# Gated recurrent layer, fp8 FFN, bidirectional state-space mixer, top-2 experts

A Trainium2 kernel in raw Bass, and a series of changes to it. Each change is traced through the code, then its result is given.

Each of the five engines runs its own instruction stream, and only hand-counted semaphores order them. At start-up VectorE and GpSimd normalise batch 0 and round the FFN weights to fp8 values in `kq`, and VectorE and ScalarE prepare the mixer weights. Layer 0 transposes the normalised rows, forms the gates in PSUM, runs the recurrence as a scan, and quantises the activations through `xq16`, `xqs`, `magic`, `xqr` and `xq`. A loop from 1 to `B` overlaps the mixer of one batch with layer 0 of the next, so its semaphore targets are mostly a multiple of the batch index plus a constant. After the last mixer the routed tokens pass through the experts in tiles of 128, and `combine` adds the weighted results to `x_all`.

## The inputs

The reference program's inputs, by name, type and shape:

~~~text
L0_attn_x: float32 [8, 512, 128]
L0_attn_W_f: float32 [128, 128]
L0_attn_b_f: float32 [128]
L0_attn_W_i: float32 [128, 128]
L0_attn_b_i: float32 [128]
L0_attn_W_h: float32 [128, 128]
L0_attn_b_h: float32 [128]
L0_ffn_kernel: bfloat16 [128, 128]
L0_ffn_input_scale: float32 [1]
L0_ffn_kernel_scale: float32 [1]
L0_ffn_bias: bfloat16 [128]
L1_attn_in_proj_w: float32 [1032, 128]
L1_attn_conv_w: float32 [768, 1, 4]
L1_attn_conv_b: float32 [768]
L1_attn_dt_bias: float32 [4]
L1_attn_A_log: float32 [4]
L1_attn_D: float32 [4]
L1_attn_fc_D_w: float32 [4, 256]
L1_attn_norm_w: float32 [256]
L1_attn_out_proj_w: float32 [128, 256]
L1_ffn_gate_w: float32 [128, 8]
L1_ffn_w1: float32 [8, 128, 256]
L1_ffn_w2: float32 [8, 256, 128]
L1_ffn_w3: float32 [8, 128, 256]
~~~

## The kernel

This version passes the check below. Parts that the changes do not touch are left out, as marked.

~~~python
from contextlib import ExitStack
import numpy as np
import concourse.bass as bass
from concourse import mybir
P = 128
B, S, D = 8, 512, 128
NT = S // P
TILES = B * NT
HEADS, HDIM = 4, 64
INNER = HEADS * HDIM
CT = INNER // P
CONV = INNER + 4 * P
TAPS = 4
E, F = 8, 256
TOP = 2
SLOT_TILES = (B * S * TOP + E * (P - 1)) // P + 1
REGION = B * S // P + 1
IDLE = E * REGION
EPS = 1e-5
CLAMP = 40.0
FP8_MIN = 2.0 ** -6
FP8_MAGIC = 1.5 * 2.0 ** 20
STEPS = 2 * NT
PAY = D + 4
DEEP = 8
F32, F32R = mybir.dt.float32, mybir.dt.float32r
BF16, U32, I32 = mybir.dt.bfloat16, mybir.dt.uint32, mybir.dt.int32
ALU, ACT, AX = mybir.AluOpType, mybir.ActivationFunctionType, mybir.AxisListType
XA, XB, BF_, CF_, BB_, CB_ = range(6)
CONV_ORDER = [XA, XB, BF_, BB_, CF_, CB_]
IDENT, AFTER, BEFORE, UPTO, FROM, ONES = range(6)
def shape_constants():
    k = np.arange(P)[:, None]
    j = np.arange(P)[None, :]
    return np.stack([k == j, k > j, k < j, k <= j, k >= j, k + j >= 0], 1).astype(np.float32)
PICKED, RANKED, ROUTED = 14, 16, 23
PLAN_PADS, PLANNED = 9, 21
EX_LAST = (SLOT_TILES - 1) // DEEP * DEEP
def unit(u):
    d, k = u % 2, u // 2
    return d, (k if d == 0 else NT - 1 - k), k
def build(nc, x, w_gates, b_gates, w_fp8, s_in, s_w, b_fp8, w_inT, conv_w, conv_b, dt_bias, a_log, d_skip,
          w_fd, norm_w, w_outT, gate_w, w13, w2, consts, iotas, token_ids, spare_ids, slots_d, pairs_d, out):
    with ExitStack() as ctx:
        def sb(name, shape, dt=F32):
            return ctx.enter_context(nc.sbuf_tensor(name, shape, dt))
        def sem(name):
            return ctx.enter_context(nc.semaphore(name))
        bank = [ctx.enter_context(nc.psum_tensor(f"bank{i}", [P, 512], F32)) for i in range(8)]
        conv_ps = bank[0:2]
        seg_ps = bank[2]
        gram_ps = bank[3]
        y_ps = bank[3:5]
        state_ps = bank[5]
        tm_ps = [bank[5], bank[2], bank[3], bank[4]]
        l0a_ps, l0b_ps = bank[6], bank[7]
        x_all = sb("x_all", [P, TILES, D])
        logits = sb("logits", [P, TILES, E])
        cst = sb("cst", [P, 6, P])
        ident, ones = cst[:, IDENT, :], cst[:, ONES, :]
        wg = sb("wg", [P, 3, P])
        bg = sb("bg", [P, 3])
        kq = sb("kq", [P, P], BF16)
        kraw = sb("kraw", [P, P], BF16)
        b8 = sb("b8", [P, 1], BF16)
        scales = sb("scales", [P, 2])
        iscale = sb("iscale", [P, 2])
        sprod = sb("sprod", [P, 1])
        w_in = sb("w_in", [P, INNER + CONV + 2 * HEADS])
        wc_hi = sb("wc_hi", [P, TAPS, CONV], F32R)
        wc_lo = sb("wc_lo", [P, TAPS, CONV], F32R)
        wz_hi = sb("wz_hi", [P, INNER], F32R)
        wz_lo = sb("wz_lo", [P, INNER], F32R)
        cb = sb("cb", [P, 6])
        dtb = sb("dtb", [P, 2 * HEADS])
        a_neg = sb("a_neg", [P, 2 * HEADS])
        dcol = sb("dcol", [P, CT])
        wfd = sb("wfd", [P, CT, INNER])
        nw = sb("nw", [P, CT])
        wout = sb("wout", [P, CT, D])
        gate = sb("gate", [P, E])
        zero16 = sb("zero16", [P, 512], BF16)
        half_neg = sb("half_neg", [P, NT])
        eps = sb("eps", [P, NT])
        carrier = sb("carrier", [P, 1])
        carrier_p = sb("carrier_p", [P, 1])
        st = sb("st", [P, NT, 6])
        mv = sb("mv", [P, NT, 2])
        vpe = sb("vpe", [P, NT])
# ... lines 90 to 97 left out
        hT = sb("hT", [P, S])
        xq16 = sb("xq16", [P, S], BF16)
        xqs = sb("xqs", [P, S])
        magic = sb("magic", [P, S])
        xqr = sb("xqr", [P, S])
        xq = sb("xq", [P, S], BF16)
# ... lines 104 to 145 left out
        posf = sb("posf", [P, TOP, NT])
        slot = sb("slot", [P, TOP, NT], U32)
        best = sb("best", [P, TOP, TILES])
        weight = sb("weight", [P, TOP, TILES])
# ... lines 150 to 152 left out
        need = sb("need", [P, E])
        upto_e = sb("upto_e", [P, E])
        base = sb("base", [P, E])
        pad_at = sb("pad_at", [P, E])
        pad_slot = sb("pad_slot", [P, E], U32)
        begun, begun_base = (work[:, n * SLOT_TILES * E:(n + 1) * SLOT_TILES * E].rearrange("p (t e) -> p t e", e=E)
                             for n in range(2))
        tile_sum, tile_base, tile_at, tile_idle = (
            work[:, (2 * E + n) * SLOT_TILES:(2 * E + n + 1) * SLOT_TILES] for n in range(4))
        tile_rev = sb("tile_rev", [P, SLOT_TILES])
        tile_e = sb("tile_e", [P, SLOT_TILES], I32)
        tile_d = sb("tile_d", [P, SLOT_TILES], I32)
        spare = sb("spare", [P, PAY])
        xe = bc[:].rearrange("p g s -> p (g s)")[:, 0:DEEP * PAY].rearrange("p (n w) -> p n w", n=DEEP)
        xeT = xnT[:, 0:2 * P].rearrange("p (q t) -> p q t", q=2)
        to_row = sb("to_row", [P, DEEP, 1], U32)
        sg = seg[:].rearrange("p a h l -> p (a h l)")[:, 0:2 * F].rearrange("p (q f) -> p q f", q=2)
        hid = dec[:].rearrange("p a h l -> p (a h l)")[:, 0:2 * F].rearrange("p (q f) -> p q f", q=2)
        hidT = mm_[:].rearrange("p a h l -> p (a h l)")[:, 0:2 * F].rearrange("p (q f) -> p q f", q=2)
        ye = zs[:].rearrange("p a (c d) -> p (a c) d", d=D)
        pair = xdt[:].rearrange("p d c (a w) -> p (d c a) w", w=D).rearrange("p (q t k) w -> p q t k w", q=2, k=TOP)
        ld_x0, ld_x, ld_a, ld_b, out_st = sem("ld_x0"), sem("ld_x"), sem("ld_a"), sem("ld_b"), sem("out_st")
        prep_v, prep_p, prep_s, prep_m, uh_r, ul_r = (
            sem(n) for n in ("prep_v", "prep_p", "prep_s", "prep_m", "uh_r", "ul_r"))
        bst, bag, var_e, rs = sem("bst"), sem("bag"), sem("var_e"), sem("rs")
        xn_r, tr1, xnT_r, pre_mm, pre_r = sem("xn_r"), sem("tr1"), sem("xnT_r"), sem("pre_mm"), sem("pre_r")
        cl_r, ex_r, ln_r, sp_r, df_r = sem("cl_r"), sem("ex_r"), sem("ln_r"), sem("sp_r"), sem("df_r")
        lh_r, cd_r, ed_r, ld_r, spd_r, li_r, gt_r = (sem(n) for n in ("lh_r", "cd_r", "ed_r", "ld_r", "spd_r", "li_r", "gt_r"))
        g_r, v_r, h_r = sem("g_r"), sem("v_r"), sem("h_r")
        q_v, q_p, ffn_mm, y_r, yb_r, hs_r = (sem(n) for n in ("q_v", "q_p", "ffn_mm", "y_r", "yb_r", "hs_r"))
        trh, x1_r, xn2_r, tr2, uT_r, lg_mm, lg_r = (sem(n) for n in ("trh", "x1_r", "xn2_r", "tr2", "uT_r", "lg_mm", "lg_r"))
        dt_mm, dt_v, dt_s, ea_mm, ea_r = (sem(n) for n in ("dt_mm", "dt_v", "dt_s", "ea_mm", "ea_r"))
        cv_mm, cv_r, tm_mm, tm_r, g_mm, gm_r, fd_mm, sk_r, nb_r, xdt_r = (
            sem(n) for n in ("cv_mm", "cv_r", "tm_mm", "tm_r", "g_mm", "gm_r", "fd_mm", "sk_r", "nb_r", "xdt_r"))
        seg_r, seg_mm, dec_r, m_r, xdd_r, yd_mm, st_mm, stp_r, st_r, yo_r, yt_r, sh_mm = (
            sem(n) for n in ("seg_r", "seg_mm", "dec_r", "m_r", "xdd_r", "yd_mm", "st_mm", "stp_r", "st_r", "yo_r", "yt_r", "sh_mm"))
        nbs_r, ya_r, yg_r, sq_r, ms_mm, ms_r, rms_r, pj_mm, acc_r = (
            sem(n) for n in ("nbs_r", "ya_r", "yg_r", "sq_r", "ms_mm", "ms_r", "rms_r", "pj_mm", "acc_r"))
        ld_w, ld_t, idle_st, scattered, padded = (sem(n) for n in ("ld_w", "ld_t", "idle_st", "scattered", "padded"))
        pair_in = [sem(f"pair_in{q}") for q in range(2)]
        xe_in, y_out = ([sem(f"{n}{q}") for q in range(DEEP)] for n in ("xe_in", "y_out"))
        route, plan, gap_exp, rank_mm, total_mm, const_r = (
            sem(n) for n in ("route", "plan", "gap_exp", "rank_mm", "total_mm", "const_r"))
        xeT_mm, xeT_r, row_r, h_mm, sg_r, hid_r, hidT_mm, hidT_r, y_mm, ye_r = (
            sem(n) for n in ("xeT_mm", "xeT_r", "row_r", "h_mm", "sg_r", "hid_r", "hidT_mm", "hidT_r", "y_mm",
                             "ye_r"))
        carried = sem("carried")
        sum1, sum2, spare_r = sem("sum1"), sem("sum2"), sem("spare_r")
        per_batch = {1: [dt_mm, pj_mm, ea_mm, ea_r, ms_mm, ms_r, rms_r],
                     2: [dt_s, g_mm, gm_r, fd_mm, sk_r, nb_r, xdt_r, nbs_r, ya_r, yg_r, sq_r],
# ... lines 203 to 206 left out
        block = ctx.enter_context(nc.Block())
        loads_a = [(cst[:], consts), (wg[:], w_gates), (bg[:], b_gates), (kraw[:], w_fp8), (b8[:], b_fp8),
                   (scales[:, 0:1], s_in.partition_broadcast(P)), (scales[:, 1:2], s_w.partition_broadcast(P))]
        loads_b = [(w_in[:], w_inT), (taps, conv_w.partition_broadcast(P)), (cb[:], conv_b),
                   (dtb[:, 0:HEADS], dt_bias.partition_broadcast(P)), (dtb[:, HEADS:], dt_bias.partition_broadcast(P)),
# ... lines 212 to 214 left out
        def _(sp):
            def store(b):
                sp.wait_ge(sum2, NT * (b + 1))
                sp.dma_start(out[b].rearrange("(t p) d -> p t d", p=P),
                             x_all[:, NT * b:NT * b + NT, :]).then_inc(out_st, 16)
            def load_x(b, done):
                sp.dma_start(x_all[:, NT * b:NT * b + NT, :], x[b].rearrange("(t p) d -> p t d", p=P)).then_inc(done, 16)
# ... lines 222 to 226 left out
            for b in range(1, B):
                load_x(b, ld_x)
            sp.wait_ge(prep_m, 5)
            sp.dma_start(ws1[:], w13).then_inc(ld_w, 16)
            sp.dma_start(ws2[:], w2).then_inc(ld_w, 16)
# ... lines 232 to 267 left out
        def _(pe):
            def l0_transpose(b):
                pe.wait_ge(xn_r, 4 * b + 4)
                if not (isinstance(b, int) and b == 0):
                    pe.wait_ge(uh_r, b)
                for j in range(NT):
                    mm = nc.tensor.transpose(l0a_ps[:, j * P:(j + 1) * P], xn[:, j, :], ident)
# ... lines 275 to 283 left out
            def l0_ffn(b):
                pe.wait_ge(pre_r, 3 * b + 2)
                pe.wait_ge(q_p, 2 * b + 2)
                nc.tensor.matmul(l0a_ps[:], kq[:], xq[:], start=True, stop=True).then_inc(ffn_mm, 1)
# ... lines 288 to 315 left out
            def mx_conv(b, n):
# ... lines 317 to 321 left out
                if n == 0:
                    pe.wait_ge(uh_r, b)
                if n < 6:
                    cols = slice(CONV_ORDER[n] * P, (CONV_ORDER[n] + 1) * P)
# ... lines 326 to 331 left out
                for part, (w, u) in enumerate(((hi, uT_hi), (lo, uT_hi), (hi, uT_lo))):
                    if part == 2 and n == 0:
                        pe.wait_ge(ul_r, b)
                    for k, one in enumerate(w):
                        mm = nc.tensor.matmul(ps[:], one, u[:, first + k:first + k + S],
# ... lines 337 to 372 left out
            def mx_clear(b, ct):
                pe.wait_ge(cv_r, 8 * b + 7 + ct)
                nc.tensor.matmul(conv_ps[ct][:], zero16[:, 0:P], zero16[:], start=True, stop=False, skip_group_check=True)
# ... lines 376 to 409 left out
            def mx_shift(b, u):
                d, c, _ = unit(u)
                pe.wait_ge(yt_r, 8 * b + u + 1)
                lo = c * P + (1 if d == 0 else -1)
                first, last = max(lo, 0), min(lo + P, S)
                for ct in range(CT):
                    mm = nc.tensor.matmul(conv_ps[ct][:, first:last], yt[:, u % 2, ct * P:(ct + 1) * P],
# ... lines 417 to 434 left out
                def l0(f, *a):
                    if nxt is not None:
                        f(nxt, *a)
# ... lines 438 to 480 left out
            def mx_head(b):
                mx_dt(b)
                mx_conv(b, 0)
                mx_conv(b, 1)
            def layer0(b):
                l0_transpose(b)
                for g in range(3):
                    l0_gates(b, g)
                l0_ffn(b)
                l0_back(b)
                l0_u(b)
                l0_logits(b)
# ... lines 493 to 502 left out
            def route_totals():
                pe.wait_ge(route, ROUTED * B)
                nc.tensor.matmul(l0b_ps[:, 0:E], ones, cum[:], start=True, stop=True).then_inc(total_mm, 1)
            def ex_transpose(i, n, first):
                pe.wait_ge(xe_in[n], (i - n) // DEEP * 16 + 16)
                if not first:
                    pe.wait_ge(xeT_r, i - 1)
                nc.tensor.transpose(bank[n % 2][:, 0:P], xe[:, n, 0:D], ident).then_inc(xeT_mm, 1)
            def tile_experts(first, count=DEEP + 8):
                return nc.values_load_multi_w_load_instructions(
                    tile_e[0:1, bass.ds(first, count)], engines=[mybir.EngineType.PE], min_val=0, max_val=E - 1,
                    skip_runtime_bounds_check_because="it counts the experts that have begun, of E, less one; 0 has")[1]
# ... lines 515 to 537 left out
            def ex_step(i, n, e_hidden, e_out):
                known = isinstance(i, int)
                if not known or i + 1 < SLOT_TILES:
                    ex_transpose(i + 1, (n + 1) % DEEP, known and i < 1)
                if not known or 0 <= i - 2 < SLOT_TILES:
                    ex_hiddenT(i - 2, (n - 2) % DEEP, known and i - 2 < 2)
                if not known or i - 3 >= 0:
                    ex_out(i - 3, (n - 3) % DEEP, known and i - 3 < 2, e_out)
                if not known or i < SLOT_TILES:
                    ex_hidden(i, n, known and i < 2, e_hidden)
            def experts():
                pe.wait_ge(acc_r, NT * (B + 1))
                pe.wait_ge(yg_r, 2 * (B + 1))
                pe.wait_ge(ms_r, B + 1)
                pe.wait_ge(ld_w, 32)
                pe.wait_ge(plan, PLANNED)
                ex_transpose(0, 0, True)
                e = tile_experts(0)
                for i in range(DEEP + 1):
                    ex_step(i, i % DEEP, e[i], e[i - 3] if i >= 3 else None)
                with pe.Fori(1, EX_LAST // DEEP) as group:
                    e = tile_experts(group * DEEP - 4)
                    for n in range(1, DEEP + 1):
                        ex_step(group * DEEP + n, n % DEEP, e[4 + n], e[4 + n - 3])
                e = tile_experts(EX_LAST - 4, SLOT_TILES - EX_LAST + 4)
                for i in range(EX_LAST + 1, SLOT_TILES + 3):
                    at = i - EX_LAST + 4
                    ex_step(i, i % DEEP, e[at] if i < SLOT_TILES else None, e[at - 3])
            pe.wait_ge(ld_a, 16 * len(loads_a))
            pe.wait_ge(prep_v, 3)
            pe.wait_ge(prep_p, 5)
            layer0(0)
            pe.wait_ge(prep_m, 8)
            mx_head(1)
            with pe.Fori(1, B) as b:
                mixer(b, b)
            mixer(B, None)
            experts()
        @block.vector
        def _(v):
            def norm_stats(b, half):
                if half == 1:
                    v.wait_ge(x1_r, b + 1)
                    v.memset(carrier[:], 0.0)
                for j in range(NT):
                    v.bn_stats(st[:, j, :], x_all[:, bass.ds(b * NT + j, 1), :]).then_inc(bst, 1)
                if half == 1 or not (isinstance(b, int) and b == 0):
                    v.wait_ge(rs, 2 * b + half)
                v.wait_ge(bst, 8 * b + 4 * half + 4)
                v.memset(carrier[:], 0.0)
                for j in range(NT):
                    v.bn_aggr(mv[:, j, :], st[:, j, :]).then_inc(bag, 1)
            def norm_apply(b, half):
                v.wait_ge(rs, 2 * b + half + 1)
                if not (isinstance(b, int) and b == 0):
                    if half == 1:
                        v.wait_ge(tr2, b)
                        v.wait_ge(scattered, 16 * NT * TOP * b)
                    else:
                        v.wait_ge(tr1, b)
                for j in range(NT):
                    v.tensor_scalar(xn[:, j, :] if half == 0 else xr[:, j, 0:D], x_all[:, bass.ds(b * NT + j, 1), :].rearrange("p a d -> p (a d)"),
                                    mv[:, j, 0:1], rstd[:, j:j + 1],
                                    ALU.subtract, ALU.mult).then_inc((xn_r, xn2_r)[half], 1)
            def l0_clamps(b):
                v.wait_ge(pre_r, 3 * b + 2)
                v.tensor_scalar(cl[:, 0:2, :], pre[:, 0:2, :], CLAMP, None, ALU.min).then_inc(cl_r, 1)
                v.wait_ge(pre_r, 3 * b + 3)
                v.tensor_scalar(cl[:, 2, :], pre[:, 2, :], 0.0, None, ALU.min).then_inc(cl_r, 1)
            def l0_quantise(b):
                v.wait_ge(xnT_r, b + 1)
                if not (isinstance(b, int) and b == 0):
                    v.wait_ge(q_p, 2 * b)
                v.tensor_copy(xq16[:], xnT[:]).then_inc(q_v, 1)
                v.wait_ge(q_v, 4 * b + 1)
                v.tensor_scalar(xqs[:], xq16[:], iscale[:, 0:1], None, ALU.mult).then_inc(q_v, 1)
                v.wait_ge(q_v, 4 * b + 2)
                v.tensor_scalar(magic[:].bitcast(U32), xqs[:].bitcast(U32), 0x7F800000, None,
                                ALU.bitwise_and).then_inc(q_v, 1)
                v.wait_ge(q_v, 4 * b + 3)
                v.tensor_scalar(magic[:], magic[:], FP8_MIN, FP8_MAGIC, ALU.max, ALU.mult).then_inc(q_v, 1)
            def l0_softplus(b):
                v.wait_ge(ln_r, b + 1)
                v.tensor_tensor(ex[:, 0:2, :], pre[:, 0:2, :], ex[:, 0:2, :], ALU.max).then_inc(sp_r, 1)
                v.wait_ge(sp_r, b + 1)
                v.tensor_tensor(diff[:], ex[:, 0, :], ex[:, 1, :], ALU.subtract).then_inc(df_r, 1)
                v.wait_ge(df_r, b + 1)
                v.tensor_scalar(cld[:], diff[:], CLAMP, None, ALU.min).then_inc(cd_r, 1)
            def l0_gatelogs(b):
                v.wait_ge(ld_r, b + 1)
                v.tensor_tensor(lgt[:, 0, :], diff[:], cld[:], ALU.max).then_inc(spd_r, 1)
                v.wait_ge(spd_r, b + 1)
                v.tensor_tensor(lgt[:, 1, :], lgt[:, 0, :], diff[:], ALU.subtract).then_inc(li_r, 1)
            def l0_recur(b):
                v.wait_ge(gt_r, b + 1)
                v.scalar_tensor_tensor(val[:], pre[:, 2, :], 0.0, lgt[:, 2, :], ALU.max, ALU.add).then_inc(g_r, 1)
                v.wait_ge(g_r, b + 1)
                v.tensor_tensor(val[:], val[:], lgt[:, 1, :], ALU.mult).then_inc(v_r, 1)
                v.wait_ge(v_r, b + 1)
                v.tensor_tensor_scan(hT[:], lgt[:, 0, :], val[:], 1.0, ALU.mult, ALU.add).then_inc(h_r, 1)
                v.wait_ge(y_r, b + 1)
                v.tensor_scalar(y16b[:], y16[:], b8[:, 0:1], None, ALU.add).then_inc(yb_r, 1)
            def l0_residual(b):
                v.wait_ge(trh, b + 1)
                rows = x_all[:, bass.ds(b * NT, NT), :]
                v.tensor_tensor(rows, rows, l0b_ps[:].rearrange("p (t d) -> p t d", t=NT), ALU.add).then_inc(x1_r, 1)
            def l0_rest(b):
                v.wait_ge(uT_r, b + 1)
                v.wait_ge(uh_r, b + 1)
                if not (isinstance(b, int) and b == 0):
                    v.wait_ge(cv_mm, 8 * b + 8)
                v.tensor_tensor(uT_lo[:, TAPS - 1:TAPS - 1 + S], uT[:, TAPS - 1:],
                                uT_hi[:, TAPS - 1:TAPS - 1 + S].bitcast(F32), ALU.subtract).then_inc(ul_r, 1)
            def l0_logits(b):
                v.wait_ge(lg_mm, b + 1)
                v.tensor_copy(logits[:, bass.ds(b * NT, NT), :],
                              l0b_ps[:, 0:NT * E].rearrange("p (t e) -> p t e", t=NT)).then_inc(lg_r, 1)
            def mx_dt(b):
# ... lines 656 to 660 left out
                v.wait_ge(dt_s, 2 * b + 2)
                v.tensor_tensor(dt[:], dtr[:], dtc[:], ALU.max).then_inc(dt_v, 2)
                v.wait_ge(dt_v, 5 * b + 4)
                v.tensor_tensor(adt[:], dt[:], a_neg[:].unsqueeze(1).to_broadcast([P, NT, 8]), ALU.mult).then_inc(dt_v, 1)
# ... lines 665 to 671 left out
            def mx_mask(b, d):
                v.wait_ge(g_mm, 2 * b + d + 1)
                v.tensor_tensor(gm[:, d, :, :], (bank[3], bank[4])[d][:].rearrange("p (c l) -> p c l", c=NT),
                                cst[:, (UPTO, FROM)[d], :].unsqueeze(1).to_broadcast([P, NT, P]),
                                ALU.mult).then_inc(gm_r, 1)
            def mx_skip(b, ct):
                v.wait_ge(fd_mm, 2 * b + ct + 1)
                v.scalar_tensor_tensor(skip[:, ct, :], (bank[3], bank[4])[ct][:], dcol[:, ct:ct + 1],
                                       xs[:, ct, 1:S + 1], ALU.add, ALU.mult).then_inc(sk_r, 1)
# ... lines 681 to 723 left out
            def mx_neighbours(b, ct):
                v.wait_ge(nb_r, 2 * b + ct + 1)
                v.wait_ge(sk_r, 2 * b + ct + 1)
                v.scalar_tensor_tensor(skip[:, ct, :], nb[:, ct, :], dcol[:, ct:ct + 1], skip[:, ct, :],
                                       ALU.mult, ALU.add).then_inc(nbs_r, 1)
# ... lines 729 to 746 left out
                def l0(f, *a):
                    if nxt is not None:
                        f(nxt, *a)
# ... lines 750 to 790 left out
            def over_e(x):
                return x.unsqueeze(2).to_broadcast([P, x.shape[1], E])
            def over_t(x, n):
                return x.unsqueeze(1).to_broadcast([P, n, E])
            def then(done, before, ins):
                before[0] = before[0] + 1
                ins.then_inc(done, 1)
                v.wait_ge(done, before[0])
            def route_picks(b):
# ... lines 800 to 802 left out
                for k in range(TOP):
                    src = logits[:, bass.ds(r0, NT), :] if k == 0 else pos[:]
                    top = best[:, k, bass.ds(r0, NT)]
                    then(route, at, v.tensor_reduce(top, src, AX.X, ALU.max))
                    then(route, at, v.tensor_tensor(oh[:], src, over_e(top), ALU.is_equal))
                    then(route, at, v.tensor_tensor(score[:], oh[:], over_t(rev[:], NT), ALU.mult))
                    then(route, at, v.tensor_reduce(low[:, k, :], score[:], AX.X, ALU.max))
                    then(route, at, v.tensor_tensor(picks[k][:], over_t(rev[:], NT), over_e(low[:, k, :]), ALU.is_equal))
                    if k == 0:
# ... lines 812 to 827 left out
            def make_plan():
                at = [0]
                tiles = iota[:]
                v.wait_ge(total_mm, 1)
                then(plan, at, v.tensor_tensor(weight[:, 1, :], best[:, 1, :], best[:, 0, :], ALU.subtract))
                then(plan, at, v.tensor_copy(count[:], l0b_ps[:, 0:E]))
                then(plan, at, v.tensor_scalar(count_i[:], count[:], float(P - 1), None, ALU.add))
                then(plan, at, v.tensor_scalar(count_i[:], count_i[:], 7, None, ALU.arith_shift_right))
                then(plan, at, v.tensor_copy(need[:], count_i[:]))
                then(plan, at, v.tensor_tensor_scan(upto_e[:], cst[:, ONES, 0:E], need[:], 0.0, ALU.mult, ALU.add))
                then(plan, at, v.tensor_tensor(base[:], upto_e[:], need[:], ALU.subtract))
                then(plan, at, v.tensor_tensor(pad_at[:], count[:], region[:], ALU.add))
                then(plan, at, v.tensor_scalar(pad_slot[:], pad_at[:], spare[:, D:D + 1], -float(B * S * TOP),
                                               ALU.add, ALU.add))
                assert at[0] == PLAN_PADS
                then(plan, at, v.tensor_tensor(begun, over_t(base[:], SLOT_TILES), over_e(tiles), ALU.is_le))
                then(plan, at, v.tensor_reduce(tile_sum, begun, AX.X, ALU.add))
                then(plan, at, v.tensor_scalar(tile_e[:], tile_sum, -1.0, None, ALU.add))
                then(plan, at, v.tensor_scalar(tile_rev[:], tile_sum, -1.0, float(E + 1), ALU.mult, ALU.add))
                then(plan, at, v.tensor_tensor(begun_base, begun, over_t(base[:], SLOT_TILES), ALU.mult))
                then(plan, at, v.tensor_reduce(tile_base, begun_base, AX.X, ALU.max))
                then(plan, at, v.tensor_tensor(tile_at, tiles, tile_base, ALU.subtract))
                then(plan, at, v.scalar_tensor_tensor(tile_at, tile_sum, float(REGION), tile_at, ALU.mult, ALU.add))
                then(plan, at, v.tensor_scalar(tile_at, tile_at, -float(REGION), None, ALU.add))
                then(plan, at, v.tensor_scalar(tile_idle, tiles, upto_e[:, E - 1:E], float(IDLE), ALU.is_ge, ALU.mult))
                then(plan, at, v.tensor_tensor(tile_at, tile_at, tile_idle, ALU.add))
                then(plan, at, v.tensor_scalar(tile_d[:], tile_at, float(IDLE), None, ALU.min))
                assert at[0] == PLANNED
            def pick_weights():
                at = [PLANNED]
                v.wait_ge(gap_exp, 1)
                then(plan, at, v.tensor_scalar(denom[:], weight[:, 1, :], 1.0, None, ALU.add))
                then(plan, at, v.reciprocal(weight[:, 0, :], denom[:]))
                then(plan, at, v.tensor_tensor(weight[:, 1, :], weight[:, 1, :], weight[:, 0, :], ALU.mult))
            def ex_product(i, n, first):
# ... lines 863 to 877 left out
            def ex_step(i, n):
                known = isinstance(i, int)
                if not known or i < SLOT_TILES:
                    ex_rows(i, n, known and i < DEEP)
                if not known or i >= 3:
                    ex_result(i - 3, (n - 3) % DEEP, known and i - 3 < DEEP)
                if not known or i < SLOT_TILES:
                    ex_product(i, n, known and i < 2)
            def experts():
                for i in range(DEEP + 3):
                    ex_step(i, i % DEEP)
                with v.Fori(1, EX_LAST // DEEP) as group:
                    for n in range(3, DEEP + 3):
                        ex_step(group * DEEP + n, n % DEEP)
                for i in range(EX_LAST + 3, SLOT_TILES + 3):
                    ex_step(i, i % DEEP)
            def combine():
                for b in range(B):
                    v.wait_ge(pair_in[b % 2], 16 * (b // 2 + 1))
                    for k, done in enumerate((sum1, sum2)):
                        if k == 1:
                            v.wait_ge(sum1, NT * (b + 1))
                        for j in range(NT):
                            t = b * NT + j
                            v.scalar_tensor_tensor(x_all[:, t, :], pair[:, b % 2, j, k, :], weight[:, k, t:t + 1],
                                                   x_all[:, t, :], ALU.mult, ALU.add).then_inc(done, 1)
            def prep_fp8():
                v.wait_ge(ld_a, 16 * len(loads_a))
                v.reciprocal(iscale[:], scales[:]).then_inc(prep_v, 1)
                v.tensor_tensor(sprod[:], scales[:, 0:1], scales[:, 1:2], ALU.mult).then_inc(prep_v, 1)
                v.tensor_scalar(bg[:, 0:2], bg[:, 0:2], -1.0, None, ALU.mult).then_inc(prep_v, 1)
                v.wait_ge(prep_v, 3)
                v.tensor_scalar(xqs[:, 0:P], kraw[:], iscale[:, 1:2], None, ALU.mult).then_inc(prep_v, 1)
                v.wait_ge(prep_v, 4)
                v.tensor_scalar(magic[:, 0:P].bitcast(U32), xqs[:, 0:P].bitcast(U32), 0x7F800000, None,
                                ALU.bitwise_and).then_inc(prep_v, 1)
                v.wait_ge(prep_v, 5)
                v.tensor_scalar(magic[:, 0:P], magic[:, 0:P], FP8_MIN, FP8_MAGIC, ALU.max, ALU.mult).then_inc(prep_v, 1)
            def prep_mixer_a():
                v.wait_ge(ld_b, 16 * len(loads_b))
                v.tensor_tensor(taps, taps, w_in[:, INNER:INNER + CONV].unsqueeze(1).to_broadcast([P, TAPS, CONV]),
                                ALU.mult).then_inc(prep_m, 1)
                v.tensor_copy(wz_hi[:], w_in[:, 0:INNER]).then_inc(prep_m, 1)
            def prep_mixer_b():
                v.wait_ge(prep_m, 3)
                v.tensor_tensor(wc_lo[:], taps, wc_hi[:].bitcast(F32), ALU.subtract).then_inc(prep_m, 1)
                v.tensor_tensor(wz_lo[:], w_in[:, 0:INNER], wz_hi[:].bitcast(F32), ALU.subtract).then_inc(prep_m, 1)
                for ct in range(CT):
                    v.tensor_scalar(wout[:, ct, :], wout[:, ct, :], nw[:, ct:ct + 1], None, ALU.mult).then_inc(prep_m, 1)
                v.wait_ge(prep_s, 1)
                v.tensor_scalar(a_neg[:], a_neg[:], -1.0, None, ALU.mult).then_inc(prep_m, 1)
            v.wait_ge(ld_x0, 16)
            v.wait_ge(prep_p, 1)
            norm_stats(0, 0)
            prep_fp8()
            norm_apply(0, 0)
            v.wait_ge(prep_p, 5)
            l0_quantise(0)
            l0_clamps(0)
            prep_mixer_a()
# ... lines 938 to 944 left out
            l0_rest(0)
            l0_logits(0)
            v.wait_ge(ld_t, 48)
            v.tensor_scalar(rev[:], iota[:, 0:E], -1.0, float(E), ALU.mult, ALU.add).then_inc(const_r, 1)
            v.tensor_scalar(region[:], iota[:, 0:E], float(REGION * P), None, ALU.mult).then_inc(const_r, 1)
            v.wait_ge(const_r, 2)
            v.wait_ge(ld_x, 16 * (B - 1))
            v.wait_ge(prep_m, 8)
            mx_dt(1)
            with v.Fori(1, B) as b:
                mixer(b, b)
            mixer(B, None)
            pick_weights()
            experts()
            combine()
        @block.scalar
        def _(s):
            act = nc.scalar.activation
            def l0_xnT(b):
                s.wait_ge(tr1, b + 1)
                if not (isinstance(b, int) and b == 0):
                    s.wait_ge(pre_mm, 3 * b)
                    s.wait_ge(q_v, 4 * b)
                act(xnT[:], l0a_ps[:], ACT.Copy).then_inc(xnT_r, 1)
            def l0_pre(b, g):
                s.wait_ge(pre_mm, 3 * b + g + 1)
                if g == 0 and not (isinstance(b, int) and b == 0):
                    s.wait_ge(g_r, b)
                act(pre[:, g, :], (l0b_ps, l0a_ps, l0b_ps)[g][:], ACT.Identity, bias=bg[:, g:g + 1],
                    scale=(1.0 if g == 2 else -1.0)).then_inc(pre_r, 1)
            def l0_exp1(b):
                s.wait_ge(cl_r, 2 * b + 2)
                act(ex, cl, ACT.Exp).then_inc(ex_r, 1)
                s.wait_ge(ex_r, b + 1)
                act(ex, ex, ACT.Ln, bias=1.0).then_inc(ln_r, 1)
            def l0_exp2(b):
                s.wait_ge(cd_r, b + 1)
                act(cld[:], cld[:], ACT.Exp).then_inc(ed_r, 1)
                s.wait_ge(ed_r, b + 1)
                act(cld[:], cld[:], ACT.Ln, bias=1.0).then_inc(ld_r, 1)
            def l0_exp3(b):
                s.wait_ge(li_r, b + 1)
                s.wait_ge(lh_r, b + 1)
                act(lgt, lgt, ACT.Exp, scale=-1.0).then_inc(gt_r, 1)
            def l0_y(b):
# ... lines 990 to 993 left out
            def l0_uT(b):
# ... lines 995 to 999 left out
                if not (isinstance(b, int) and b == 0):
                    s.wait_ge(ul_r, b)
                act(uT_hi[:, TAPS - 1:TAPS - 1 + S], l0a_ps[:], ACT.Copy).then_inc(uh_r, 1)
            def mx_dt(b):
                s.wait_ge(dt_v, 5 * b + 2)
# ... lines 1005 to 1029 left out
            def mx_sums(b):
                s.wait_ge(ea_mm, b + 1)
                act(ea[:].rearrange("p a c h -> p (a c h)"), state_ps[:, 0:64], ACT.Exp).then_inc(ea_r, 1)
# ... lines 1033 to 1038 left out
            def mx_squares(b, ct):
                s.wait_ge(yg_r, 2 * b + ct + 1)
                act(skip[:, ct, :], yg[:, ct, :], ACT.Square).then_inc(sq_r, 1)
            def mixer(b, nxt):
                def l0(f, *a):
                    if nxt is not None:
                        f(nxt, *a)
# ... lines 1046 to 1076 left out
            def mx_head(b):
                mx_dt(b)
                mx_conv(b, 0)
                mx_conv(b, 1)
            def ex_step(i, n):
                known = isinstance(i, int)
                if not known or i + 1 < SLOT_TILES:
                    ex_xT(i + 1, (n + 1) % DEEP, known and i + 1 < 2)
                if not known or i >= 2:
                    s.wait_ge(hidT_mm, i - 1)
                    if not known or i >= 4:
                        s.wait_ge(y_mm, i - 3)
                    act(hidT[:, n % 2, :], bank[4 + n % 2][:, 0:F], ACT.Copy).then_inc(hidT_r, 1)
                if not known or i < SLOT_TILES:
                    s.wait_ge(h_mm, i + 1)
                    if not known or i >= 2:
                        s.wait_ge(hid_r, i - 1)
                    act(sg[:, n % 2, :], bank[2 + n % 2][:, 0:F], ACT.Silu).then_inc(sg_r, 1)
            def ex_xT(i, n, first):
                s.wait_ge(xeT_mm, i + 1)
                if not first:
                    s.wait_ge(h_mm, i - 1)
                act(xeT[:, n % 2, :], bank[n % 2][:, 0:P], ACT.Copy).then_inc(xeT_r, 1)
            def experts():
                ex_xT(0, 0, True)
                for i in range(DEEP):
                    ex_step(i, i % DEEP)
                with s.Fori(1, EX_LAST // DEEP) as group:
                    for n in range(DEEP):
                        ex_step(group * DEEP + n, n)
                for i in range(EX_LAST, SLOT_TILES + 2):
                    ex_step(i, i % DEEP)
            nc.scalar.preload_act_table_set("natural_log_exp_and_others")
            s.wait_ge(prep_v, 3)
            l0_xnT(0)
            for g in range(3):
                l0_pre(0, g)
            l0_exp1(0)
            s.wait_ge(ld_b, 16 * len(loads_b))
            act(a_neg[:], a_neg[:], ACT.Exp).then_inc(prep_s, 1)
            s.wait_ge(prep_m, 2)
            l0_exp2(0)
            act(wc_hi[:], taps, ACT.Copy).then_inc(prep_m, 1)
            l0_exp3(0)
            l0_y(0)
            l0_uT(0)
            mx_head(1)
            with s.Fori(1, B) as b:
                mixer(b, b)
            mixer(B, None)
            experts()
        @block.gpsimd
        def _(g):
            def norm_rstd(b, half):
                g.wait_ge(bag, 8 * b + 4 * half + 4)
                g.tensor_tensor(vpe[:], mv[:, :, 1], eps[:], ALU.add).then_inc(var_e, 1)
                g.wait_ge(var_e, 2 * b + half + 1)
                g.tensor_tensor(rstd[:], vpe[:], half_neg[:], ALU.pow).then_inc(rs, 1)
            def l0_round(b):
                g.wait_ge(q_v, 4 * b + 4)
                g.tensor_tensor(xqr[:], xqs[:], magic[:], ALU.add).then_inc(q_p, 1)
                g.wait_ge(q_p, 2 * b + 1)
                if not (isinstance(b, int) and b == 0):
                    g.wait_ge(ffn_mm, b)
                g.tensor_tensor(xq[:], xqr[:], magic[:], ALU.subtract).then_inc(q_p, 1)
            def l0_candidate(b):
                g.wait_ge(ln_r, b + 1)
                if not (isinstance(b, int) and b == 0):
                    g.wait_ge(h_r, b)
                g.tensor_tensor(lgt[:, 2, :], ex[:, 2, :], cl[:, 2, :], ALU.subtract).then_inc(lh_r, 1)
            def l0_sum(b):
                g.wait_ge(h_r, b + 1)
                g.wait_ge(yb_r, b + 1)
                g.tensor_tensor(hT[:], hT[:], y16b[:], ALU.add).then_inc(hs_r, 1)
            def mx_segments(b, u):
                d, c, _ = unit(u)
                if u == 0:
                    g.wait_ge(dt_v, 5 * b + 5)
                if u >= 2:
                    g.wait_ge(seg_mm, 8 * b + u - 1)
                g.tensor_tensor(seg[:, u % 2, :, :],
                                adt[:, c, d * HEADS:(d + 1) * HEADS].unsqueeze(2).to_broadcast([P, HEADS, P]),
                                cst[:, (UPTO, FROM)[d], :].unsqueeze(1).to_broadcast([P, HEADS, P]),
                                ALU.mult).then_inc(seg_r, 1)
            def mx_neighbours(b, ct):
                g.wait_ge(cv_r, 8 * b + ct + 1)
                g.wait_ge(nbs_r, 2 * b)
                g.tensor_tensor(nb[:, ct, :], xs[:, ct, 0:S], xs[:, ct, 2:S + 2], ALU.add).then_inc(nb_r, 1)
            def mx_rms(b):
                g.wait_ge(ms_r, b + 1)
                g.tensor_tensor(rms[:], ms[:], half_neg[:], ALU.pow).then_inc(rms_r, 1)
            def mixer(b, nxt):
                def l0(f, *a):
                    if nxt is not None:
                        f(nxt, *a)
# ... lines 1172 to 1188 left out
            def carry(i):
                g.wait_ge(carried, i)
                g.tensor_tensor(carrier_p[:], eps[:, 0:1], eps[:, 0:1], ALU.mult).then_inc(carried, 1)
# ... lines 1192 to 1207 left out
                carry(B + i + 1)
                g.indirect_dma_start(pairs_d, bass.IndirectOffsetOnAxis(ap=to_row[:, n, :], axis=0),
                                     ye[:, n, :], None, bounds_check=B * S * TOP - 1,
                                     oob_is_err=False).then_inc(y_out[n], 16)
            def experts():
                with g.Fori(0, SLOT_TILES // DEEP) as group:
                    for n in range(DEEP):
                        ex_scatter(group * DEEP + n, n)
            g.sem_inc(carried, 1)
            for per, sems in per_batch.items():
                for one in sems:
                    g.sem_inc(one, per)
            g.memset(cum[:], 0.0)
            g.memset(spare[:], 0.0).then_inc(spare_r, 1)
            g.memset(eps[:], EPS)
            g.memset(half_neg[:], -0.5).then_inc(prep_p, 1)
            g.memset(zero16[:], 0.0).then_inc(prep_p, 1)
            for u in (uT, uT_hi, uT_lo):
                g.memset(u[:, 0:TAPS - 1].bitcast(F32), 0.0)
            g.memset(xs[:, :, 0:1], 0.0)
            g.memset(xs[:, :, S + 1:S + 2], 0.0).then_inc(prep_p, 1)
            norm_rstd(0, 0)
            g.wait_ge(prep_v, 6)
            g.tensor_tensor(xqr[:, 0:P], xqs[:, 0:P], magic[:, 0:P], ALU.add).then_inc(prep_p, 1)
            g.wait_ge(prep_p, 4)
            g.tensor_tensor(kq[:], xqr[:, 0:P], magic[:, 0:P], ALU.subtract).then_inc(prep_p, 1)
            l0_round(0)
            l0_candidate(0)
            l0_sum(0)
            norm_rstd(0, 1)
            with g.Fori(1, B) as b:
                mixer(b, b)
            mixer(B, None)
            experts()
def kernel(L0_attn_x, L0_attn_W_f, L0_attn_b_f, L0_attn_W_i, L0_attn_b_i, L0_attn_W_h, L0_attn_b_h, L0_ffn_kernel,
           L0_ffn_input_scale, L0_ffn_kernel_scale, L0_ffn_bias, L1_attn_in_proj_w, L1_attn_conv_w, L1_attn_conv_b,
           L1_attn_dt_bias, L1_attn_A_log, L1_attn_D, L1_attn_fc_D_w, L1_attn_norm_w, L1_attn_out_proj_w,
           L1_ffn_gate_w, L1_ffn_w1, L1_ffn_w2, L1_ffn_w3):
    import concourse.bacc as bacc
    from concourse.bass_utils import run_bass_kernel_spmd as run
    a = np.asarray
    def columns(w):
        return a(w).reshape(-1, P).T
    def rows(w):
        return a(w).reshape(-1, P, a(w).shape[-1]).transpose(1, 0, 2)
# ... lines 1253 to 1277 left out
    aps = {k: nc.dram_tensor(f"in_{k}", v.shape, mybir.dt.from_np(v.dtype), kind="ExternalInput").ap()
           for k, v in ins.items()}
    out = nc.dram_tensor("out", (B, S, D), F32, kind="ExternalOutput").ap()
    slots_d = nc.dram_tensor("slots", ((IDLE + 1) * P, PAY), F32, kind="Internal").ap()
    pairs_d = nc.dram_tensor("pairs", (B * S * TOP + P, D), F32, kind="Internal").ap()
# ... lines 1283 to 1286 left out
~~~

## The check

Each version is built for the chip and then run in the instruction-level simulator with its race detector on. The run must end, and the outputs must be finite and agree with the reference within bounds. A version can fail by a data race (a PSUM bank conflict among them), a semaphore race, a deadlock, NaN or inf, wrong values, a read of memory that it has not written, or a refusal by the build. The simulator fills memory that was never written with NaN and refuses most reads of bytes that still belong to an earlier tile.

## Change 1, to the kernel above

~~~diff
--- before.py
+++ after.py
@@ -34,6 +34,7 @@
     j = np.arange(P)[None, :]
     return np.stack([k == j, k > j, k < j, k <= j, k >= j, k + j >= 0], 1).astype(np.float32)
 PICKED, RANKED, ROUTED = 14, 16, 23
+SCALED = 15
 PLAN_PADS, PLANNED = 9, 21
 EX_LAST = (SLOT_TILES - 1) // DEEP * DEEP
 def unit(u):
@@ -64,7 +65,7 @@
         kraw = sb("kraw", [P, P], BF16)
         b8 = sb("b8", [P, 1], BF16)
         scales = sb("scales", [P, 2])
-        iscale = sb("iscale", [P, 2])
+        inv_hi, inv_lo, scale_hi, scale_lo, rest = (sb(n, [P, 2]) for n in ("inv_hi", "inv_lo", "scale_hi", "scale_lo", "rest"))
         sprod = sb("sprod", [P, 1])
         w_in = sb("w_in", [P, INNER + CONV + 2 * HEADS])
         wc_hi = sb("wc_hi", [P, TAPS, CONV], F32R)
@@ -564,7 +565,6 @@
                     at = i - EX_LAST + 4
                     ex_step(i, i % DEEP, e[at] if i < SLOT_TILES else None, e[at - 3])
             pe.wait_ge(ld_a, 16 * len(loads_a))
-            pe.wait_ge(prep_v, 3)
             pe.wait_ge(prep_p, 5)
             layer0(0)
             pe.wait_ge(prep_m, 8)
@@ -609,12 +609,14 @@
                 if not (isinstance(b, int) and b == 0):
                     v.wait_ge(q_p, 2 * b)
                 v.tensor_copy(xq16[:], xnT[:]).then_inc(q_v, 1)
-                v.wait_ge(q_v, 4 * b + 1)
-                v.tensor_scalar(xqs[:], xq16[:], iscale[:, 0:1], None, ALU.mult).then_inc(q_v, 1)
-                v.wait_ge(q_v, 4 * b + 2)
+                v.wait_ge(q_v, 5 * b + 1)
+                v.tensor_scalar(xqs[:], xq16[:], inv_hi[:, 0:1], None, ALU.mult).then_inc(q_v, 1)
+                v.wait_ge(q_v, 5 * b + 2)
+                v.scalar_tensor_tensor(xqs[:], xq16[:], inv_lo[:, 0:1], xqs[:], ALU.mult, ALU.add).then_inc(q_v, 1)
+                v.wait_ge(q_v, 5 * b + 3)
                 v.tensor_scalar(magic[:].bitcast(U32), xqs[:].bitcast(U32), 0x7F800000, None,
                                 ALU.bitwise_and).then_inc(q_v, 1)
-                v.wait_ge(q_v, 4 * b + 3)
+                v.wait_ge(q_v, 5 * b + 4)
                 v.tensor_scalar(magic[:], magic[:], FP8_MIN, FP8_MAGIC, ALU.max, ALU.mult).then_inc(q_v, 1)
             def l0_softplus(b):
                 v.wait_ge(ln_r, b + 1)
@@ -903,16 +905,27 @@
                                                    x_all[:, t, :], ALU.mult, ALU.add).then_inc(done, 1)
             def prep_fp8():
                 v.wait_ge(ld_a, 16 * len(loads_a))
-                v.reciprocal(iscale[:], scales[:]).then_inc(prep_v, 1)
                 v.tensor_tensor(sprod[:], scales[:, 0:1], scales[:, 1:2], ALU.mult).then_inc(prep_v, 1)
                 v.tensor_scalar(bg[:, 0:2], bg[:, 0:2], -1.0, None, ALU.mult).then_inc(prep_v, 1)
-                v.wait_ge(prep_v, 3)
-                v.tensor_scalar(xqs[:, 0:P], kraw[:], iscale[:, 1:2], None, ALU.mult).then_inc(prep_v, 1)
-                v.wait_ge(prep_v, 4)
-                v.tensor_scalar(magic[:, 0:P].bitcast(U32), xqs[:, 0:P].bitcast(U32), 0x7F800000, None,
-                                ALU.bitwise_and).then_inc(prep_v, 1)
-                v.wait_ge(prep_v, 5)
-                v.tensor_scalar(magic[:, 0:P], magic[:, 0:P], FP8_MIN, FP8_MAGIC, ALU.max, ALU.mult).then_inc(prep_v, 1)
+                at = [2]
+                v.wait_ge(prep_v, 2)
+                then(prep_v, at, v.reciprocal(inv_lo[:], scales[:]))
+                then(prep_v, at, v.tensor_scalar(inv_hi[:].bitcast(U32), inv_lo[:].bitcast(U32), 0xFFFFF000, None,
+                                                 ALU.bitwise_and))
+                then(prep_v, at, v.tensor_scalar(scale_hi[:].bitcast(U32), scales[:].bitcast(U32), 0xFFFFF000, None,
+                                                 ALU.bitwise_and))
+                then(prep_v, at, v.tensor_tensor(scale_lo[:], scales[:], scale_hi[:], ALU.subtract))
+                then(prep_v, at, v.tensor_tensor(scale_hi[:], scale_hi[:], inv_hi[:], ALU.mult))
+                then(prep_v, at, v.tensor_tensor(scale_lo[:], scale_lo[:], inv_hi[:], ALU.mult))
+                then(prep_v, at, v.tensor_scalar(rest[:], scale_hi[:], -1.0, 1.0, ALU.mult, ALU.add))
+                then(prep_v, at, v.tensor_tensor(rest[:], rest[:], scale_lo[:], ALU.subtract))
+                then(prep_v, at, v.tensor_tensor(inv_lo[:], rest[:], inv_lo[:], ALU.mult))
+                then(prep_v, at, v.tensor_scalar(xqs[:, 0:P], kraw[:], inv_hi[:, 1:2], None, ALU.mult))
+                then(prep_v, at, v.scalar_tensor_tensor(xqs[:, 0:P], kraw[:], inv_lo[:, 1:2], xqs[:, 0:P], ALU.mult, ALU.add))
+                then(prep_v, at, v.tensor_scalar(magic[:, 0:P].bitcast(U32), xqs[:, 0:P].bitcast(U32), 0x7F800000, None,
+                                                 ALU.bitwise_and))
+                then(prep_v, at, v.tensor_scalar(magic[:, 0:P], magic[:, 0:P], FP8_MIN, FP8_MAGIC, ALU.max, ALU.mult))
+                assert at[0] == SCALED
             def prep_mixer_a():
                 v.wait_ge(ld_b, 16 * len(loads_b))
                 v.tensor_tensor(taps, taps, w_in[:, INNER:INNER + CONV].unsqueeze(1).to_broadcast([P, TAPS, CONV]),
@@ -964,7 +977,7 @@
                 s.wait_ge(tr1, b + 1)
                 if not (isinstance(b, int) and b == 0):
                     s.wait_ge(pre_mm, 3 * b)
-                    s.wait_ge(q_v, 4 * b)
+                    s.wait_ge(q_v, 5 * b)
                 act(xnT[:], l0a_ps[:], ACT.Copy).then_inc(xnT_r, 1)
             def l0_pre(b, g):
                 s.wait_ge(pre_mm, 3 * b + g + 1)
@@ -1107,7 +1120,7 @@
                 for i in range(EX_LAST, SLOT_TILES + 2):
                     ex_step(i, i % DEEP)
             nc.scalar.preload_act_table_set("natural_log_exp_and_others")
-            s.wait_ge(prep_v, 3)
+            s.wait_ge(prep_v, 2)
             l0_xnT(0)
             for g in range(3):
                 l0_pre(0, g)
@@ -1133,7 +1146,7 @@
                 g.wait_ge(var_e, 2 * b + half + 1)
                 g.tensor_tensor(rstd[:], vpe[:], half_neg[:], ALU.pow).then_inc(rs, 1)
             def l0_round(b):
-                g.wait_ge(q_v, 4 * b + 4)
+                g.wait_ge(q_v, 5 * b + 5)
                 g.tensor_tensor(xqr[:], xqs[:], magic[:], ALU.add).then_inc(q_p, 1)
                 g.wait_ge(q_p, 2 * b + 1)
                 if not (isinstance(b, int) and b == 0):
@@ -1227,7 +1240,7 @@
             g.memset(xs[:, :, 0:1], 0.0)
             g.memset(xs[:, :, S + 1:S + 2], 0.0).then_inc(prep_p, 1)
             norm_rstd(0, 0)
-            g.wait_ge(prep_v, 6)
+            g.wait_ge(prep_v, SCALED)
             g.tensor_tensor(xqr[:, 0:P], xqs[:, 0:P], magic[:, 0:P], ALU.add).then_inc(prep_p, 1)
             g.wait_ge(prep_p, 4)
             g.tensor_tensor(kq[:], xqr[:, 0:P], magic[:, 0:P], ALU.subtract).then_inc(prep_p, 1)
~~~

The change replaces `iscale` with a two-part reciprocal, `inv_hi` plus `inv_lo`, adds one scaling step per batch, and renumbers the waits on `prep_v` and `q_v`. Two things are to be checked: whether every wait on `q_v` and `prep_v` matches the five increments per batch and the `SCALED` total, and whether `sprod` and `bg` are finished before any engine reads them under the altered start-up waits.

`l0_quantise` now increments `q_v` five times per batch: the copy into `xq16`, two steps on `xqs`, the mask into `magic` and its scaling. Its own waits, `5 * b + 1` to `5 * b + 4`, are each met by the instruction just before. `l0_round` waits for `5 * b + 5`, the last write of `magic`, and `l0_xnT` for `5 * b`, the previous batch's five. For `prep_v`, `sprod` and `bg` give 2; thirteen calls of `then` start at `at = [2]` and end at 15, which is `SCALED`. GpSimd waits for 15 before it reads `xqs` and `magic`, and VectorE passes `prep_p` at 5 before `l0_quantise(0)` rewrites them. All counts agree. The values hold too: `inv_lo` first holds the full reciprocal and `inv_hi` its leading bits, and the last write of `inv_lo` is one minus scale times `inv_hi`, times that reciprocal, so `inv_hi` plus `inv_lo` is again the reciprocal of the scale.

The third increment of `prep_v` stands behind `v.wait_ge(prep_v, 2)`, so count 2 means that `sprod` and the negated `bg` are both complete. ScalarE waits for 2 ahead of `l0_xnT(0)` and every `l0_pre`. TensorE waits for `prep_p` at 5, which needs the increment on `kq`, itself behind `g.wait_ge(prep_v, SCALED)`. Layer 0 starts on both engines with the two buffers finished.

Verdict: it passes the check.

Result: the version passed the check.

## Change 2, on top of change 1

~~~diff
--- before.py
+++ after.py
@@ -1240,7 +1240,7 @@
             g.memset(xs[:, :, 0:1], 0.0)
             g.memset(xs[:, :, S + 1:S + 2], 0.0).then_inc(prep_p, 1)
             norm_rstd(0, 0)
-            g.wait_ge(prep_v, SCALED)
+            g.wait_ge(prep_v, 6)
             g.tensor_tensor(xqr[:, 0:P], xqs[:, 0:P], magic[:, 0:P], ALU.add).then_inc(prep_p, 1)
             g.wait_ge(prep_p, 4)
             g.tensor_tensor(kq[:], xqr[:, 0:P], magic[:, 0:P], ALU.subtract).then_inc(prep_p, 1)
~~~

The change makes the GpSimd engine wait for `prep_v` at 6, in place of `SCALED`, before it rounds the kernel weights. Two things are to be checked: whether `prep_v` at 6 implies that the last writes of `xqs[:, 0:P]` and `magic[:, 0:P]` in `prep_fp8` have finished, and whether the subtraction into `kq` reads the same `magic` that was added into `xqr`.

In the version it starts from, `prep_fp8` raises `prep_v` one step at a time: `sprod` 1, `bg` 2, the reciprocal 3, `inv_hi` 4, `scale_hi` 5, `scale_lo` 6. Steps 7 to 11 finish `inv_lo`; 12 and 13 write `xqs[:, 0:P]`, and 14 and 15 write `magic[:, 0:P]`. VectorE waits after every step from the second on, and before `prep_fp8` it has issued, apart from two waits, only `norm_stats(0, 0)`, which does not touch `xqs`. Count 6 therefore proves only that the steps up to `scale_lo` are done. The GpSimd add may start with five steps, 7 to 11, still to come before the first write of `xqs` at step 12, and it reads memory that was never written.

The subtraction into `kq` waits for `prep_p` at 4, which is the add's own completion and says nothing about VectorE. Steps 14 and 15 write `magic` with no order against either GpSimd instruction, so the add and the subtraction may see different values. This is a second fault. The add stands before the subtraction in GpSimd's stream, so its read of unwritten `xqs` is met first.

Verdict: it reads memory that it has not written, or goes out of bounds.

Result: the version read memory that it had not written, or went out of bounds.

~~~text
RuntimeError: Attempt to read data for sbuf tensor xqs (id: 51) accessed memory that's uninitialized
~~~

## Change 3, to the kernel above

~~~diff
--- before.py
+++ after.py
@@ -564,7 +564,6 @@
                     at = i - EX_LAST + 4
                     ex_step(i, i % DEEP, e[at] if i < SLOT_TILES else None, e[at - 3])
             pe.wait_ge(ld_a, 16 * len(loads_a))
-            pe.wait_ge(prep_v, 3)
             pe.wait_ge(prep_p, 5)
             layer0(0)
             pe.wait_ge(prep_m, 8)
@@ -1107,7 +1106,7 @@
                 for i in range(EX_LAST, SLOT_TILES + 2):
                     ex_step(i, i % DEEP)
             nc.scalar.preload_act_table_set("natural_log_exp_and_others")
-            s.wait_ge(prep_v, 3)
+            s.wait_ge(prep_v, 2)
             l0_xnT(0)
             for g in range(3):
                 l0_pre(0, g)
~~~

The change removes the TensorE wait on `prep_v` at 3 and lowers the ScalarE start-up wait on `prep_v` from 3 to 2. Two things are to be checked: whether the negation of `bg[:, 0:2]`, the third increment of `prep_v`, is ordered before `l0_pre` reads `bg`, and whether TensorE's remaining waits on `ld_a` and `prep_p` cover every operand that `layer0(0)` reads.

`prep_fp8` raises `prep_v` six times: `iscale` 1, `sprod` 2, `bg` 3, the scaled weights 4, the mask 5, `magic` 6. At count 2 ScalarE may pass with the negation of `bg` pending. Its next instruction, `l0_xnT(0)`, waits for `tr1` at 1 and copies `l0a_ps`, the bank that `l0_transpose(0)` fills. TensorE starts that transpose behind `pe.wait_ge(xn_r, 4 * b + 4)`, and VectorE issues `norm_apply(0, 0)`, which gives `xn_r`, after `prep_fp8` and its `v.wait_ge(prep_v, 3)`. `l0_pre` follows `l0_xnT(0)`, so it reads the negated `bg`.

`prep_p` receives five increments: `half_neg`, `zero16`, the last `xs` memset, `xqr` and `kq`. A wait for 5 needs all of them, and the last two stand behind `g.wait_ge(prep_v, 6)`. TensorE's wait for `prep_p` at 5 thus already implies `prep_v` at 6. `ld_a` brings `ident` and `wg`, `prep_p` covers `kq`, `xn_r` covers `xn`, and `l0_ffn` waits for `q_p` at 2 before it reads `xq`. The operands stay covered.

Verdict: it passes the check.

Result: the version passed the check.

## Change 4, to the kernel above

~~~diff
--- before.py
+++ after.py
@@ -964,7 +964,7 @@
                 s.wait_ge(tr1, b + 1)
                 if not (isinstance(b, int) and b == 0):
                     s.wait_ge(pre_mm, 3 * b)
-                    s.wait_ge(q_v, 4 * b)
+                    s.wait_ge(q_v, 5 * b)
                 act(xnT[:], l0a_ps[:], ACT.Copy).then_inc(xnT_r, 1)
             def l0_pre(b, g):
                 s.wait_ge(pre_mm, 3 * b + g + 1)
~~~

The change makes `l0_xnT` wait, for every batch after the first, until `q_v` reaches `5 * b` in place of `4 * b`. Two things are to be checked: whether `q_v` can reach `5 * b` without the `xnT_r` increment that this same `l0_xnT(b)` gives, and whether the wait keeps the write of `xnT` behind the previous batch's copy into `xq16`.

`l0_quantise` carries four increments of `q_v`, so batch 0 leaves the count at 4. `l0_xnT(0)` skips the edited wait because its index is the integer 0. For `b` = 1 ScalarE must see `5 * b` = 5. The fifth increment belongs to `v.tensor_copy(xq16[:], xnT[:])` in `l0_quantise(1)`, which stands behind `v.wait_ge(xnT_r, b + 1)`, a wait for 2. `xnT_r` is 1 after batch 0, and its second increment is attached to the very activation in `l0_xnT(1)` that ScalarE is holding. ScalarE waits for `q_v` at 5 from VectorE, and VectorE waits for `xnT_r` at 2 from ScalarE. The circle is closed at the first batch of the loop.

The reader that this wait keeps ahead of the write of `xnT` is the previous batch's copy into `xq16`, the first of its four steps, at count `4 * b - 3`. Four per batch covers that copy; five per batch would also cover it, but asks for a step of batch `b` itself. GpSimd's `l0_round(1)`, which needs 8, stops as well, so the run cannot end.

Verdict: it deadlocks.

Result: the version deadlocked.

~~~text
DeadlockException: Deadlock detected!
simulate(): machine quiescent with 7 timeline(s) still parked — deadlock:
  Core 0: ACT waits for DVE, DVE waits for ACT.
  The program has branches, so an instruction said to be still to come may never run.
  Core 0: ACT is stuck at I-3196 (Activation, kernel.py:968): q_v (Sem135) is 4 and must be >= 5. DVE I-2253 (TensorCopy, kernel.py:611) would add 1, but comes 1 instruction after I-2252, where DVE is stuck; 3 more instructions would add to it.
  Core 0: DVE is stuck at I-2252 (EventSemaphore, just before kernel.py:611): xnT_r (Sem117) is 1 and must be >= 2. ACT I-3196 (Activation, kernel.py:968) would add 1, but ACT is stuck at it.
[cut]
~~~

## Change 5, to the kernel above

~~~diff
--- before.py
+++ after.py
@@ -1133,7 +1133,7 @@
                 g.wait_ge(var_e, 2 * b + half + 1)
                 g.tensor_tensor(rstd[:], vpe[:], half_neg[:], ALU.pow).then_inc(rs, 1)
             def l0_round(b):
-                g.wait_ge(q_v, 4 * b + 4)
+                g.wait_ge(q_v, 5 * b + 5)
                 g.tensor_tensor(xqr[:], xqs[:], magic[:], ALU.add).then_inc(q_p, 1)
                 g.wait_ge(q_p, 2 * b + 1)
                 if not (isinstance(b, int) and b == 0):
~~~

The change makes `l0_round` wait for `q_v` at `5 * b + 5` in place of `4 * b + 4` before it adds `magic` to `xqs`. Two things are to be checked: whether `l0_quantise` can raise `q_v` to `5 * b + 5` without a `q_p` increment that `l0_round(b)` has still to give, and whether `xqs` and `magic` hold batch `b` when the add reads them.

`l0_quantise(0)` increments `q_v` four times, while `l0_round(0)` now waits for 5. The fifth increment is the copy in `l0_quantise(1)`, which first requires `v.wait_ge(q_p, 2 * b)`, a wait for 2. Both increments of `q_p` for batch 0 are given by `l0_round(0)`, behind the wait that is not met. GpSimd needs `q_v` at 5 from VectorE, and VectorE would need `q_p` at 2 from GpSimd.

The other compute engines stop before batch 1 is reached. `l0_candidate(0)` stands behind `l0_round(0)` on GpSimd, so `lh_r` stays 0. ScalarE's `l0_exp3(0)` waits for `lh_r` at 1, and VectorE's `l0_recur(0)` waits for the `gt_r` that `l0_exp3(0)` would give. TensorE's `l0_ffn(0)` waits for `q_p` at 2.

For the contents of the buffers, the fourth increment of a batch is attached to the last write of `magic`, so at `4 * b + 4` both `xqs` and `magic` hold batch `b`. A fifth count for batch 0 adds only batch 1's `xq16`. The add never reads anything, because the kernel deadlocks first.

Verdict: it deadlocks.

Result: the version deadlocked.

~~~text
DeadlockException: Deadlock detected!
simulate(): machine quiescent with 26 timeline(s) still parked — deadlock:
  core 0 I-2019: parked on SemWait { wait: SyncWait { sync_type: semaphore, id: 131, ant_name: Some("gt_r"), wait_mode: sem_ge_imm, wait_value: Some(1), wait_reg: None }, receive_overhead_ns: 7 }
  core 0 I-2021: parked on DeviceAcquire { device: Engine { engine: DVE, component: WAIT_STAGE }, role: OTHER, parts: DeviceParts { mask: 65535, mode: 0 } }
  core 0 I-2023: parked on DeviceAcquire { device: Engine { engine: DVE, component: WAIT_STAGE }, role: OTHER, parts: DeviceParts { mask: 65535, mode: 0 } }
  core 0 I-2025: parked on DeviceAcquire { device: Engine { engine: DVE, component: WAIT_STAGE }, role: OTHER, parts: DeviceParts { mask: 65535, mode: 0 } }
[cut]
~~~
